# A change to a kernel

A Trainium2 kernel in Tile for eight cores. Each change is traced through the code before it is run; then its result is given, and at the end why.

## The reference

~~~python
import numpy as np
import jax
import jax.numpy as jnp
def _softmax(x, axis=-1):
    return jax.nn.softmax(x, axis=axis)
def _gelu(x):
    return jax.nn.gelu(x, approximate=True)
def _silu(x):
    return jax.nn.silu(x)
def _sigmoid(x):
    return jax.nn.sigmoid(x)
def _layernorm(x, axis=-1, eps=1e-05):
    m = jnp.mean(x, axis=axis, keepdims=True)
    v = jnp.var(x, axis=axis, keepdims=True)
    return (x - m) / jnp.sqrt(v + eps)
def _scatter_add(tgt, idx, src, axis=0):
    return tgt.at[idx].add(src)
def _segment_sum(src, seg, n):
    return jax.ops.segment_sum(src, seg, n)
kernel_name = 'mk_sandwich_d1_jaxref_r4_703b8e'
def setup_float32(seed: int=0):
    np.random.seed(seed)
    _w = jnp.asarray
    def _L0_attn_setup():
        import jax, jax.numpy as jnp
        import numpy as np
        B, L, D_MODEL, D_STATE = (8, 1024, 256, 64)
        key = jax.random.key(0)
        k1, k2, k3, k4 = jax.random.split(key, 4)
        u = jax.random.normal(k1, (B, L, D_MODEL), dtype=jnp.float32)
        A_log = jnp.log(jnp.arange(1, D_STATE + 1, dtype=jnp.float32))
        D = jax.random.normal(k2, (D_MODEL,), dtype=jnp.float32)
        C_re = jax.random.normal(k3, (D_MODEL, D_STATE), dtype=jnp.float32)
        C_im = jax.random.normal(k4, (D_MODEL, D_STATE), dtype=jnp.float32)
        log_dt = jnp.log(jnp.full((D_MODEL,), 0.01, dtype=jnp.float32))
        return {'u': u, 'A_log': A_log, 'D': D, 'C_re': C_re, 'C_im': C_im, 'log_dt': log_dt}
    _L0_attn_in = _L0_attn_setup()
    def _L0_ffn_setup():
        import jax, jax.numpy as jnp
        import numpy as np
        E = 8
        K = 2
        DIM = 256
        DFF = 512
        def _moe(x, Wg, bg, w1, w2):
            B, S, D = x.shape
            t = x.reshape(-1, D)
            logits = t @ Wg.T + bg
            probs = jax.nn.softmax(logits, axis=-1)
            topw, topi = jax.lax.top_k(probs, K)
            topw = topw / jnp.sum(topw, axis=-1, keepdims=True)
            combine = jnp.sum(jax.nn.one_hot(topi, E, dtype=t.dtype) * topw[..., None], axis=1)
            def body(acc, packed):
                w1e, w2e, ce = packed
                h = t @ w1e.T
                gate, up = jnp.split(h, 2, axis=-1)
                a = jax.nn.silu(gate) * up
                o = a @ w2e.T
                return (acc + ce[:, None] * o, None)
            out, _ = jax.lax.scan(body, jnp.zeros_like(t), (w1, w2, combine.T))
            return out.reshape(B, S, D)
        key = jax.random.key(0)
        ks = jax.random.split(key, 5)
        B, S = (4, 512)
        x = jax.random.normal(ks[0], (B, S, DIM), dtype=jnp.float32)
        Wg = jax.random.normal(ks[1], (E, DIM), dtype=jnp.float32) * 0.02
        bg = jax.random.normal(ks[2], (E,), dtype=jnp.float32) * 0.02
        w1 = jax.random.normal(ks[3], (E, DFF, DIM), dtype=jnp.float32) * 0.02
        w2 = jax.random.normal(ks[4], (E, DIM, DFF // 2), dtype=jnp.float32) * 0.02
        return {'x': x, 'Wg': Wg, 'bg': bg, 'w1': w1, 'w2': w2}
    _L0_ffn_in = _L0_ffn_setup()
    _d = {'L0_attn_u': _L0_attn_in['u'], 'L0_attn_A_log': _L0_attn_in['A_log'], 'L0_attn_D': _L0_attn_in['D'], 'L0_attn_C_re': _L0_attn_in['C_re'], 'L0_attn_C_im': _L0_attn_in['C_im'], 'L0_attn_log_dt': _L0_attn_in['log_dt'], 'L0_ffn_Wg': _L0_ffn_in['Wg'], 'L0_ffn_bg': _L0_ffn_in['bg'], 'L0_ffn_w1': _L0_ffn_in['w1'], 'L0_ffn_w2': _L0_ffn_in['w2']}
    _x0 = _d['L0_attn_u']
    _d['L0_attn_u'] = jax.random.normal(jax.random.fold_in(jax.random.key(0), 1), (8, 2048, 256), dtype=_x0.dtype)
    del _x0
    return _d
def reference_float32(L0_attn_u, L0_attn_A_log, L0_attn_D, L0_attn_C_re, L0_attn_C_im, L0_attn_log_dt, L0_ffn_Wg, L0_ffn_bg, L0_ffn_w1, L0_ffn_w2):
    def _L0_attn_ref(u, A_log, D, C_re, C_im, log_dt):
        import jax, jax.numpy as jnp
        import numpy as np
        B, L, D_MODEL, D_STATE = (8, 1024, 256, 64)
        L_ = u.shape[1]
        dt = jnp.exp(log_dt)
        A = -jnp.exp(A_log)
        t = jnp.arange(L_, dtype=u.dtype)
        at = dt[:, None, None] * A[None, None, :] * t[None, :, None]
        K = jnp.einsum('mn,mln->ml', C_re, jnp.exp(at))
        u_f = jnp.fft.rfft(u.transpose(0, 2, 1), n=2 * L_)
        k_f = jnp.fft.rfft(K, n=2 * L_)
        y = jnp.fft.irfft(u_f * k_f, n=2 * L_)[..., :L_]
        return y.transpose(0, 2, 1) + u * D
    def _L0_ffn_ref(x, Wg, bg, w1, w2):
        import jax, jax.numpy as jnp
        import numpy as np
        E = 8
        K = 2
        DIM = 256
        DFF = 512
        def _moe(x, Wg, bg, w1, w2):
            B, S, D = x.shape
            t = x.reshape(-1, D)
            logits = t @ Wg.T + bg
            probs = jax.nn.softmax(logits, axis=-1)
            topw, topi = jax.lax.top_k(probs, K)
            topw = topw / jnp.sum(topw, axis=-1, keepdims=True)
            combine = jnp.sum(jax.nn.one_hot(topi, E, dtype=t.dtype) * topw[..., None], axis=1)
            def body(acc, packed):
                w1e, w2e, ce = packed
                h = t @ w1e.T
                gate, up = jnp.split(h, 2, axis=-1)
                a = jax.nn.silu(gate) * up
                o = a @ w2e.T
                return (acc + ce[:, None] * o, None)
            out, _ = jax.lax.scan(body, jnp.zeros_like(t), (w1, w2, combine.T))
            return out.reshape(B, S, D)
        return _moe(x, Wg, bg, w1, w2)
    x = L0_attn_u
    x = x + _layernorm(_L0_attn_ref(_layernorm(x, axis=-1), L0_attn_A_log, L0_attn_D, L0_attn_C_re, L0_attn_C_im, L0_attn_log_dt), axis=-1)
    x = x + _layernorm(_L0_ffn_ref(_layernorm(x, axis=-1), L0_ffn_Wg, L0_ffn_bg, L0_ffn_w1, L0_ffn_w2), axis=-1)
    return x
_drawn_inputs = setup_float32
def setup_float32(seed=0):
    import zlib
    import numpy as np
    out = dict(_drawn_inputs(seed))
    spreads = {'L0_attn_log_dt': (-4.605170249938965, 0.2)}
    factors = {}
    for name, (base, spread) in spreads.items():
        noise = np.random.default_rng([zlib.crc32(name.encode()), seed]).standard_normal(out[name].shape)
        drawn = base * np.exp(spread * noise) if base else spread * noise
        out[name] = jnp.asarray(drawn.astype(out[name].dtype))
    for name, factor in factors.items():
        out[name] = (out[name] * factor).astype(out[name].dtype)
    return out
def setup_inputs():
    return {k: jnp.asarray(v).astype(jnp.bfloat16) for k, v in setup_float32(0).items()}
def reference(**inputs):
    out = reference_float32(**{k: v.astype(jnp.float32) for k, v in inputs.items()})
    return jax.tree.map(lambda v: v.astype(jnp.bfloat16), out)
~~~

## The kernel

This version passes the check below.

~~~python
import numpy as np
import concourse.bass as bass
import concourse.tile as tile
from concourse import mybir
F32 = mybir.dt.float32
F16 = mybir.dt.float16
BF16 = mybir.dt.bfloat16
ALU = mybir.AluOpType
ACTF = mybir.ActivationFunctionType
AX = mybir.AxisListType
PSUM = bass.MemoryType.PSUM
DRAM = bass.MemoryType.DRAM
GROUPS = [list(range(8))]
P = 128
NCH = 16
MC = 32
NS = 64
EPS = 1e-5
def input_shard_spec():
    ax = ("core_a", "core_b", "hbm")
    return {
        "L0_attn_u": (ax, None, None),
        "L0_attn_D": (ax,),
        "L0_attn_C_re": (ax, None),
        "L0_attn_log_dt": (ax,),
        "L0_ffn_w1": (ax, None, None),
        "L0_ffn_w2": (ax, None, None),
    }
def kernel(tc, ins, outs):
    nc = tc.nc
    out = outs[0]
    u = ins["L0_attn_u"]
    V, S, G, T = nc.vector, nc.scalar, nc.gpsimd, nc.tensor
    from contextlib import ExitStack
    with ExitStack() as es:
        cp = es.enter_context(tc.tile_pool(name="const", bufs=1))
        big = es.enter_context(tc.tile_pool(name="big", bufs=1))
        sm = es.enter_context(tc.tile_pool(name="small", bufs=3))
        wk = es.enter_context(tc.tile_pool(name="work", bufs=3))
        cvs = ExitStack()
        cv = cvs.enter_context(tc.tile_pool(name="conv", bufs=1))
        CW = 128 + 255 + 129 + 1 + 128 + 256
        cst = np.zeros((P, CW), np.float16)
        cst[:, 0:128] = np.eye(P)
        cst[np.arange(P), 128 + 127 - np.arange(P)] = 1.0
        cst[:, 383:512] = np.arange(129)[None, :]
        cst[:, 512] = -(127.0 - np.arange(P))
        cst[0, 513] = 1.0
        cst[0, 641 : 641 + 64] = 1.0
        cst[0, 641 + 128 + 64 : 641 + 256] = 1.0
        cst_t = nc.inline_tensor(cst, name="c_all")
        c16 = cp.tile([P, CW], F16, name="c16")
        xt = big.tile([P, NCH, 256], BF16, name="xt")
        prow = cp.tile([1, 128], BF16, name="prow")
        cd = cp.tile([MC, 2, NS], BF16, name="cd")
        S.dma_start(out=prow[:, 0:64], in_=ins["L0_attn_A_log"][:].rearrange("(o m) -> o m", o=1))
        S.dma_start(out=prow[:, 64:96], in_=ins["L0_attn_log_dt"][:].rearrange("(o m) -> o m", o=1))
        nc.sync.dma_start(out=xt[:, 0:4, :], in_=u[0, 0:512, :].rearrange("(c p) d -> p c d", p=P))
        G.dma_start(out=c16[:], in_=cst_t[:, :])
        S.dma_start(
            out=cd[:], in_=ins["L0_attn_C_re"][:, :].unsqueeze(1).to_broadcast([MC, 2, NS])
        )
        S.dma_start(out=prow[:, 96:128], in_=ins["L0_attn_D"][:].rearrange("(o m) -> o m", o=1))
        for g in range(1, 4):
            nc.sync.dma_start(
                out=xt[:, 4 * g : 4 * g + 4, :],
                in_=u[0, 512 * g : 512 * (g + 1), :].rearrange("(c p) d -> p c d", p=P),
            )
        w1n = cp.tile([P, 4, 256], BF16, name="w1n")
        nc.sync.dma_start(out=w1n[:], in_=ins["L0_ffn_w1"][0].rearrange("(b p) d -> p b d", p=P))
        w2n = cp.tile([P, 2, 256], BF16, name="w2n")
        nc.sync.dma_start(out=w2n[:], in_=ins["L0_ffn_w2"][0].rearrange("(b p) k -> p b k", p=P))
        wgn = cp.tile([8, 256], BF16, name="wgn")
        nc.sync.dma_start(out=wgn[:], in_=ins["L0_ffn_Wg"][:, :])
        bgb = cp.tile([P, 8], BF16, name="bgb")
        nc.sync.dma_start(out=bgb[:], in_=ins["L0_ffn_bg"][:].partition_broadcast(P))
        S.preload_act_table_set("natural_log_exp_and_others")
        idh = c16[:, 0:128]
        jbig = c16[:, 128:383]
        iota = c16[:, 383:512]
        row0 = c16[0:1, 513:641]
        half = [c16[0:1, 641:769], c16[0:1, 769:897]]
        eps_t = cp.tile([P, 1], F32, name="eps_t")
        V.memset(eps_t[:], EPS)
        ones = cp.tile([1, P], BF16, name="ones")
        V.memset(ones[:], 1.0)
        E1 = cv.tile([P, 16, 2, P], F16, name="E1")
        Gz = cv.tile([P, 16, 2, P], F16, name="Gz")
        AQ = cv.tile([P, 16, 8, 16], F32, name="AQ")
        aq = cv.tile([P, 16], F32, name="aq")
        um = cv.tile([P, 8, 17, MC], F16, name="um")
        T0 = cv.tile([P, MC, P], F16, name="T0")
        cnz = cv.tile([P, 16, 2], F16, name="cnz")
        V.memset(um[:, :, 0, :], 0.0)
        V.memset(E1[:, :, 0, 64:128], 0.0)
        V.memset(E1[:, :, 1, 0:64], 0.0)
        V.memset(Gz[64:128, :, 0, :], 0.0)
        V.memset(Gz[0:64, :, 1, :], 0.0)
        V.memset(AQ[:, :, :, 0:1], 0.0)
        V.memset(cnz[:], 0.0)
        def ln_consts(stats, n, want_nmr=True):
            sme = sm.tile([P, n], F32, name="sme")
            V.tensor_tensor(sme[:], stats[:, :, 1], stats[:, :, 4], op=ALU.add)
            dme = sm.tile([P, n], F32, name="dme")
            V.tensor_tensor(dme[:], stats[:, :, 1], stats[:, :, 4], op=ALU.subtract)
            vs = sm.tile([P, n], F32, name="vs")
            V.tensor_tensor(vs[:], stats[:, :, 2], stats[:, :, 5], op=ALU.add)
            d2 = sm.tile([P, n], F32, name="d2")
            V.scalar_tensor_tensor(d2[:], dme[:], 0.25, dme[:], op0=ALU.mult, op1=ALU.mult)
            var = sm.tile([P, n], F32, name="var")
            V.scalar_tensor_tensor(var[:], vs[:], 1.0 / 256, d2[:], op0=ALU.mult, op1=ALU.add)
            return sme, var
        def rstd_act(var, n):
            lv = sm.tile([P, n], F32, name="lv")
            S.activation(lv[:], var[:], ACTF.Ln, bias=eps_t[:])
            rs = sm.tile([P, n], F32, name="rs")
            S.activation(rs[:], lv[:], ACTF.Exp, scale=-0.5)
            return rs
        MAGIC = float(0x5F3759DF)
        def rstd_dve(var, n):
            v = sm.tile([P, n], F32, name="nv")
            V.tensor_scalar(v[:], var[:], EPS, None, op0=ALU.add)
            y = sm.tile([P, n], F32, name="ny")
            V.tensor_scalar(
                y[:].bitcast(mybir.dt.int32), v[:].bitcast(mybir.dt.int32), -0.5, MAGIC, op0=ALU.mult, op1=ALU.add
            )
            for _ in range(3):
                a = sm.tile([P, n], F32, name="na")
                V.scalar_tensor_tensor(a[:], y[:], -0.5, y[:], op0=ALU.mult, op1=ALU.mult)
                b = sm.tile([P, n], F32, name="nb")
                V.tensor_tensor(b[:], a[:], v[:], op=ALU.mult)
                y2 = sm.tile([P, n], F32, name="ny")
                V.scalar_tensor_tensor(y2[:], b[:], 1.5, y[:], op0=ALU.add, op1=ALU.mult)
                y = y2
            return y
        def neg_mean_rstd(sme, rs, n):
            nm = sm.tile([P, n], F32, name="nm%d" % n)
            V.scalar_tensor_tensor(nm[:], sme[:], -0.5, rs[:], op0=ALU.mult, op1=ALU.mult)
            return nm
        ENG = mybir.EngineType
        ms = tc.manual_schedule(engines={ENG.PE, ENG.Activation, ENG.DVE})
        ms.__enter__()
        kp = cvs.enter_context(tc.tile_pool(name="kprep", bufs=1))
        kps_ = ExitStack()
        kpp = kps_.enter_context(tc.tile_pool(name="kps", bufs=1, space=PSUM))
        tpp = kps_.enter_context(tc.tile_pool(name="tpp", bufs=3, space=PSUM))
        pp = kpp.tile([P, 160], F32, name="pp")
        T.matmul(pp[:, 0:96], ones[:], prow[:, 0:96], start=True, stop=True)
        T.matmul(pp[0:64, 96:97], prow[:, 0:64], ones[:, 0:1], start=True, stop=True)
        T.matmul(pp[64:128, 96:97], prow[:, 0:64], ones[:, 0:1], start=True, stop=True)
        for h in range(2):
            T.matmul(
                pp[:, 97:113], half[h], prow[:, 64:96].rearrange("p (q h) -> p h q", h=2)[:, h, :],
                start=(h == 0), stop=(h == 1),
            )
        ep = kp.tile([P, 113], F32, name="ep")
        S.activation(ep[:], pp[:, 0:113], ACTF.Exp)
        lamb, dtb, lamc, dtp = ep[:, 0:64], ep[:, 64:96], ep[:, 96:97], ep[:, 97:113]
        neg = kp.tile([P, 1], F32, name="neg")
        G.tensor_copy(neg[:], c16[:, 512:513])
        idb = cp.tile([P, P], BF16, name="idb")
        G.tensor_copy(idb[:], idh)
        cwp = kpp.tile([P, MC + 16], BF16, name="cwp")
        ctp = cwp[:, 0:MC]
        T.transpose(ctp, cd[:].rearrange("m h n -> m (h n)"), idb[0:MC, 0:MC])
        nld = kp.tile([P, 16], F32, name="nld")
        Z = kp.tile([P, 16, 129], F32, name="Z")
        W = kp.tile([P, 16, 2, NS], F32, name="W")
        xs = cv.tile([P, 8, NCH, MC], F16, name="xs")
        wall = big.tile([P, 8, 1536], BF16, name="wall")
        wsrc = big.tile([P, 1536], BF16, name="wsrc")
        wps = kpp.tile([P, 12, P], BF16, name="wps")
        EX = kp.tile([P, 16, 129], F16, name="EX")
        kth = kp.tile([P, MC], F16, name="kth")
        wgT = cp.tile([P, 2, 8], F16, name="wgT")
        wgp = cwp[:, MC:].rearrange("p (h e) -> p h e", h=2)
        rs_, nm_, sv = {}, {}, {}
        def ln1_stats(g):
            st = sm.tile([P, 4, 6], F32, name="st1")
            for k in range(4):
                V.bn_stats(st[:, k, :], xt[:, 4 * g + k, :])
            sv[g] = ln_consts(st, 4)
        def ln1_rstd(g):
            rs_[g] = rstd_act(sv[g][1], 4)
        def ln1_nm(g):
            nm_[g] = neg_mean_rstd(sv[g][0], rs_[g], 4)
        def ln1_norm(g, k, eng):
            c = 4 * g + k
            dst = xs[:, :, c, :]
            src = xt[:, c, :].rearrange("p (s m) -> p s m", s=8)
            if eng == 0:
                V.tensor_scalar(dst, src, rs_[g][:, k : k + 1], nm_[g][:, k : k + 1], op0=ALU.mult, op1=ALU.add)
            else:
                S.activation(dst, src, ACTF.Identity, scale=rs_[g][:, k : k + 1], bias=nm_[g][:, k : k + 1])
        ln1_stats(0)
        ln1_rstd(0)
        V.tensor_scalar(nld[:], dtp, lamc, -1.0, op0=ALU.mult, op1=ALU.mult)
        G.tensor_tensor(
            Z[:],
            nld[:].unsqueeze(2).to_broadcast([P, 16, 129]),
            iota.unsqueeze(1).to_broadcast([P, 16, 129]),
            op=ALU.mult,
        )
        S.activation(aq[:], nld[:], ACTF.Exp, scale=128.0)
        ctv = ctp.rearrange("p (q h) -> p q h", h=2)
        V.tensor_copy(cnz[0:64, :, 0], ctv[0:64, :, 0])
        V.tensor_copy(cnz[64:128, :, 1], ctv[64:128, :, 1])
        ln1_stats(1)
        ln1_rstd(1)
        ln1_nm(0)
        ln1_norm(0, 0, 0)
        ln1_norm(0, 1, 0)
        ln1_norm(0, 2, 1)
        ln1_norm(0, 3, 1)
        G.tensor_tensor(
            W[:].rearrange("p q h n -> p (q h) n"),
            dtb.unsqueeze(2).to_broadcast([P, MC, NS]),
            lamb.unsqueeze(1).to_broadcast([P, MC, NS]),
            op=ALU.mult,
        )
        for h in range(2):
            for b in range(4):
                T.transpose(wps[:, 4 * h + b, :], w1n[:, b, 128 * h : 128 * h + 128], idb[:])
        for kb in range(2):
            for b in range(2):
                T.transpose(wps[:, 8 + 2 * kb + b, :], w2n[:, b, 128 * kb : 128 * kb + 128], idb[:])
        for h in range(2):
            T.transpose(wgp[:, h, :], wgn[:, 128 * h : 128 * h + 128], idb[0:8, 0:8])
        ln1_stats(2)
        ln1_rstd(2)
        ln1_nm(1)
        ln1_norm(1, 0, 0)
        ln1_norm(1, 1, 0)
        ln1_norm(1, 2, 1)
        ln1_norm(1, 3, 1)
        S.activation(EX[:, 0:8, :], Z[:, 0:8, :], ACTF.Exp)
        ln1_stats(3)
        ln1_rstd(3)
        ln1_nm(2)
        ln1_norm(2, 0, 0)
        ln1_norm(2, 1, 0)
        ln1_norm(2, 2, 0)
        ln1_norm(2, 3, 1)
        S.activation(EX[:, 8:16, :], Z[:, 8:16, :], ACTF.Exp)
        ln1_nm(3)
        ln1_norm(3, 0, 0)
        ln1_norm(3, 1, 0)
        ln1_norm(3, 2, 0)
        ln1_norm(3, 3, 1)
        kps = pp[:, 128:160]
        T.matmul(kps, row0, prow[:, 96:128], start=True, stop=False)
        for q in range(16):
            T.matmul(kps[:, 2 * q : 2 * q + 2], EX[:, q, 0:128], cnz[:, q, :], start=False, stop=(q == 15))
        V.tensor_copy(kth[:], kps)
        V.tensor_copy(wgT[:], wgp)
        S.activation(wsrc[:], wps[:].rearrange("p a b -> p (a b)"), ACTF.Copy)
        S.activation(E1[:, :, 0, 0:64], W[:, :, 0, :], ACTF.Exp, scale=neg[:])
        S.activation(E1[:, :, 1, 64:128], W[:, :, 1, :], ACTF.Exp, scale=neg[:])
        with tc.collective(replica_groups=GROUPS, shared_outs=[um[:], wall[:]], sems=2) as cx:
            i1 = cx.remote_dma_broadcast_einops(
                um[:, :, 1:17, :], xs[:], remote_sem=cx.sems[0], rearrange="R p S c m -> S p R c m"
            )
            i2 = cx.remote_dma_broadcast_einops(
                wall[:], wsrc[:], remote_sem=cx.sems[1], repeat="R p f -> S p R f"
            )
            cx.wait_inc(cx.sems[0], i1, acquire=[um[:]])
            cx.wait_inc(cx.sems[1], i2, acquire=[wall[:]])
        for q in range(16):
            G.tensor_copy(AQ[:, q, :, 1:16], aq[:, q : q + 1].unsqueeze(2).to_broadcast([P, 8, 15]))
        G.tensor_tensor(
            Gz[64:128, :, 1, :], EX[64:128, :, 1:129], cnz[64:128, :, 1:2].to_broadcast([64, 16, P]), op=ALU.mult
        )
        for ib in range(8):
            tps0 = tpp.tile([P, 16, MC], F32, name="tps0")
            for ii in range(16):
                i = 16 * ib + ii
                T.matmul(tps0[:, ii, :], jbig[:, 127 - i : 255 - i], kth[:], start=True, stop=True)
            dst = T0[:, :, 16 * ib : 16 * ib + 16].rearrange("p m i -> p i m")
            if ib % 2 == 0:
                V.tensor_copy(dst, tps0[:])
            else:
                S.activation(dst, tps0[:], ACTF.Copy)
            if ib == 4:
                V.tensor_tensor(
                    Gz[0:64, :, 0, :], EX[0:64, :, 1:129], cnz[0:64, :, 0:1].to_broadcast([64, 16, P]), op=ALU.mult
                )
        kps_.close()
        ys = cv.tile([P, 2, 8, 8, MC], F16, name="ys")
        yr = big.tile([P, 2, 8, 8, MC], F16, name="yr")
        with tc.tile_pool(name="vps", bufs=2, space=PSUM) as vpp, tc.tile_pool(name="yps", bufs=5, space=PSUM) as ypp:
            vt, yt, xt_ = {}, {}, {}
            def conv_v(g):
                vt[g] = vpp.tile([P, 4, P], F32, name="vp")
                for k in range(4):
                    q = 4 * g + k
                    for h in range(2):
                        T.matmul(
                            vt[g][:, k, :], E1[:, q, h, :], um[:, :, 0:16, 2 * q + h], start=(h == 0), stop=(h == 1)
                        )
            def conv_scan(g):
                sx = xt_[g] = wk.tile([P, 4, P], F16, name="sx")
                V.tensor_tensor_scan(
                    sx[:].rearrange("p k t -> p (k t)"),
                    AQ[:, 4 * g : 4 * g + 4].rearrange("p k b c -> p (k b c)"),
                    vt[g][:].rearrange("p k t -> p (k t)"),
                    0.0,
                    op0=ALU.mult,
                    op1=ALU.add,
                )
            def conv_y(g):
                for j in range(2):
                    yp = ypp.tile([P, 4, P], F32, name="yp")
                    for kk in range(4):
                        q, h = 4 * g + 2 * j + kk // 2, kk % 2
                        T.matmul(yp[:, kk, :], T0[:, 2 * q + h, :], um[:, :, 1:17, 2 * q + h], start=True, stop=False)
                        T.matmul(yp[:, kk, :], Gz[:, q, h, :], xt_[g][:, q - 4 * g, :], start=False, stop=True)
                    m0 = 8 * g + 4 * j
                    for cf in range(2):
                        dst = ys[:, cf, :, :, m0 : m0 + 4].rearrange("p b c m -> p m b c")
                        ysrc = yp[:].rearrange("p m (b f c) -> p m b f c", b=8, f=2)[:, :, :, cf, :]
                        if j == 0 or g < 2 or cf == 0:
                            S.activation(dst, ysrc, ACTF.Copy)
                        else:
                            V.tensor_copy(dst, ysrc)
            conv_v(0)
            conv_scan(0)
            conv_v(1)
            conv_scan(1)
            conv_y(0)
            conv_v(2)
            conv_scan(2)
            conv_y(1)
            conv_v(3)
            conv_scan(3)
            conv_y(2)
            conv_y(3)
            with tc.collective(replica_groups=GROUPS, shared_outs=[yr[:]], sems=2) as cx:
                inc = [
                    cx.remote_dma_broadcast_einops(
                        yr[:, pc], ys[:, pc], remote_sem=cx.sems[pc], rearrange="R p S c m -> S p R c m"
                    )
                    for pc in range(2)
                ]
                for pc in range(2):
                    cx.wait_inc(cx.sems[pc], inc[pc], acquire=[yr[:, pc]])
        cvs.close()
        late = es.enter_context(tc.tile_pool(name="late", bufs=1))
        t1 = late.tile([P, NCH, 256], F32, name="t1")
        xT = late.tile([P, 2, 2048], F16, name="xT")
        mine = late.tile([P, NCH, 256], BF16, name="mine")
        cres = cp.tile([P, NCH], F32, name="cres")
        ce = cp.tile([P, NCH, 8], F32, name="ce")
        mh = cp.tile([P, 16], F32, name="mh")
        G.memset(mh[:], -0.5)
        rk = cp.tile([P, 8], F32, name="rk")
        V.tensor_scalar(rk[:], iota[:, 0:8], -1.0, 8.0, op0=ALU.mult, op1=ALU.add)
        ms.__exit__(None, None, None)
        evp = es.enter_context(tc.tile_pool(name="evp", bufs=2))
        hps = es.enter_context(tc.tile_pool(name="hps", bufs=2, space=PSUM))
        ops_ = es.enter_context(tc.tile_pool(name="ops", bufs=2, space=PSUM))
        tps = es.enter_context(tc.tile_pool(name="tps", bufs=1, space=PSUM))
        def stats_(src, n, fast=False):
            st = sm.tile([P, n, 6], F32, name="st%d" % n)
            for k in range(n):
                V.bn_stats(st[:, k, :], src(k))
                yield
            dme = sm.tile([P, n], F32, name="dme%d" % n)
            V.tensor_tensor(dme[:], st[:, :, 1], st[:, :, 4], op=ALU.subtract)
            vs = sm.tile([P, n], F32, name="vs%d" % n)
            V.scalar_tensor_tensor(vs[:], st[:, :, 2], 256.0 * EPS, st[:, :, 5], op0=ALU.add, op1=ALU.add)
            sme = sm.tile([P, n], F32, name="sme%d" % n)
            V.tensor_tensor(sme[:], st[:, :, 1], st[:, :, 4], op=ALU.add)
            yield
            d2 = sm.tile([P, n], F32, name="d2%d" % n)
            V.scalar_tensor_tensor(d2[:], dme[:], 0.25, dme[:], op0=ALU.mult, op1=ALU.mult)
            yield
            var = sm.tile([P, n], F32, name="var%d" % n)
            V.scalar_tensor_tensor(var[:], vs[:], 1.0 / 256, d2[:], op0=ALU.mult, op1=ALU.add)
            rs = sm.tile([P, n], F32, name="rs%d" % n)
            G.tensor_tensor(rs[:], var[:], mh[:, 0:n], op=ALU.pow)
            for _ in range(0 if fast else 4):
                yield
            return sme, rs
        busy = []
        def stage(c0, n, fast):
            fh = c0 // 8
            sme, rs = yield from stats_(lambda k: yr[:, fh, :, (c0 + k) % 8, :], n, fast)
            for k in range(n):
                c = c0 + k
                V.scalar_tensor_tensor(
                    t1[:, c, :].rearrange("p (r m) -> p r m", r=8),
                    yr[:, fh, :, c % 8, :],
                    rs[:, k : k + 1],
                    xt[:, c, :].rearrange("p (r m) -> p r m", r=8),
                    op0=ALU.mult,
                    op1=ALU.add,
                )
                yield
            V.scalar_tensor_tensor(cres[:, c0 : c0 + n], sme[:], -0.5, rs[:], op0=ALU.mult, op1=ALU.mult)
            sme, rs = yield from stats_(lambda k: t1[:, c0 + k, :], n, fast)
            nm = neg_mean_rstd(sme, rs, n)
            yield
            xn = wk.tile([P, 4, 256], F16, name="xn")
            for k in range(n):
                if fast and k % 2:
                    V.tensor_scalar(
                        xn[:, k, :], t1[:, c0 + k, :], rs[:, k : k + 1], nm[:, k : k + 1], op0=ALU.mult, op1=ALU.add
                    )
                else:
                    S.activation(
                        xn[:, k, :], t1[:, c0 + k, :], ACTF.Identity, scale=rs[:, k : k + 1], bias=nm[:, k : k + 1]
                    )
                yield
            for _ in range(3):
                yield
            while busy:
                yield
            busy.append(c0)
            tp = tps.tile([P, 2, 512], F16, name="tp")
            for k in range(n):
                for h in range(2):
                    T.transpose(tp[:, h, 128 * k : 128 * k + 128], xn[:, k, 128 * h : 128 * h + 128], idh)
            for _ in range(3):
                yield
            for h in range(2):
                dst = xT[:, h, 128 * c0 : 128 * (c0 + n)]
                if fast and h:
                    V.tensor_copy(dst, tp[:, h, 0 : 128 * n])
                else:
                    S.activation(dst, tp[:, h, 0 : 128 * n], ACTF.Copy)
                yield
            for _ in range(2):
                yield
            lg = tps.tile([P, 4, 8], F32, name="lg")
            for k in range(n):
                for h in range(2):
                    T.matmul(
                        lg[:, k, :], xT[:, h, 128 * (c0 + k) : 128 * (c0 + k) + 128], wgT[:, h, :],
                        start=(h == 0), stop=(h == 1),
                    )
            for _ in range(3):
                yield
            sh = [P, n, 8]
            l1 = sm.tile(sh, F32, name="l1_%d" % n)
            V.tensor_tensor(l1[:], lg[:, 0:n, :], bgb[:].unsqueeze(1).to_broadcast(sh), op=ALU.add)
            busy.pop()
            yield
            sel, mx = [], []
            for r in range(2):
                m = sm.tile([P, n], F32, name="m%d_%d" % (r, n))
                V.tensor_reduce(m[:], l1[:], axis=AX.X, op=ALU.max)
                yield
                eq = sm.tile(sh, F32, name="eq%d_%d" % (r, n))
                V.tensor_tensor(eq[:], l1[:], m[:].unsqueeze(2).to_broadcast(sh), op=ALU.is_equal)
                yield
                V.tensor_tensor(eq[:], eq[:], rk[:].unsqueeze(1).to_broadcast(sh), op=ALU.mult)
                yield
                fm = sm.tile([P, n], F32, name="fm%d_%d" % (r, n))
                V.tensor_reduce(fm[:], eq[:], axis=AX.X, op=ALU.max)
                yield
                V.tensor_tensor(eq[:], eq[:], fm[:].unsqueeze(2).to_broadcast(sh), op=ALU.is_equal)
                yield
                sel.append(eq)
                mx.append(m)
                if r == 0:
                    l2 = sm.tile(sh, F32, name="l2_%d" % n)
                    V.scalar_tensor_tensor(l2[:], eq[:], -1e30, l1[:], op0=ALU.mult, op1=ALU.add)
                    l1 = l2
                    yield
            df = sm.tile([P, n], F32, name="df_%d" % n)
            V.tensor_tensor(df[:], mx[0][:], mx[1][:], op=ALU.subtract)
            yield
            th = sm.tile([P, n], F32, name="th_%d" % n)
            S.activation(th[:], df[:], ACTF.Tanh, scale=0.5)
            yield
            yield
            dif = sm.tile(sh, F32, name="dif_%d" % n)
            V.tensor_tensor(dif[:], sel[0][:], sel[1][:], op=ALU.subtract)
            sumv = sm.tile(sh, F32, name="sumv_%d" % n)
            V.tensor_tensor(sumv[:], sel[0][:], sel[1][:], op=ALU.add)
            yield
            V.tensor_tensor(dif[:], dif[:], th[:].unsqueeze(2).to_broadcast(sh), op=ALU.mult)
            yield
            V.tensor_tensor(dif[:], dif[:], sumv[:], op=ALU.add)
            yield
            V.tensor_scalar(ce[:, c0 : c0 + n, :], dif[:], 0.5, None, op0=ALU.mult)
            yield
        def finish(c0, n, acc, last):
            sme, rs = yield from stats_(lambda k: acc[:, k, :], n, last)
            nm = neg_mean_rstd(sme, rs, n)
            bb = sm.tile([P, n], F32, name="bb%d" % n)
            V.tensor_tensor(bb[:], nm[:], cres[:, c0 : c0 + n], op=ALU.add)
            yield
            for k in range(n):
                ob = wk.tile([P, 256], F32, name="ob")
                S.activation(ob[:], acc[:, k, :], ACTF.Identity, scale=rs[:, k : k + 1], bias=bb[:, k : k + 1])
                (V if last else G).tensor_tensor(mine[:, c0 + k, :], ob[:], t1[:, c0 + k, :], op=ALU.add)
                yield
            every = evp.tile([P, 8, n, 256], BF16, name="every%d" % n)
            with tc.collective(replica_groups=GROUPS, shared_outs=[every[:]], sems=1) as cx:
                i1 = cx.remote_dma_broadcast_einops(
                    every[:], mine[:, c0 : c0 + n, :], remote_sem=cx.sems[0], repeat="R p c d -> S p R c d"
                )
                cx.wait_inc(cx.sems[0], i1, acquire=[every[:]])
            nb = 8 if n > 1 else 4
            for k in range(n):
                for b in range(0, 8, nb):
                    nc.sync.dma_start(
                        out=out[b : b + nb, 128 * (c0 + k) : 128 * (c0 + k + 1), :].rearrange("b p d -> p b d"),
                        in_=every[:, b : b + nb, k, :],
                    )
            yield
        side = []
        def pull(n):
            for _ in range(n):
                for w in side[:2]:
                    if next(w, 0) == 0:
                        side.remove(w)
        def drain(w):
            while w in side:
                pull(1)
            for _ in w:
                pass
        accs, at = {}, {}
        def w1_step(grp, e):
            c0, n = grp
            nt = 128 * n
            xg = xT[:, :, 128 * c0 : 128 * c0 + nt]
            w1e = wall[:, e, 0:1024].rearrange("p (h f) -> p h f", h=2)
            a = at[(grp, e)] = wk.tile([P, 2, 512], F16, name="a")
            nb = 1 if n == 4 else 2
            for b0 in range(0, 2, nb):
                gp = hps.tile([P, 512], F32, name="gp")
                up = hps.tile([P, 512], F32, name="up")
                for o, dst in ((0, gp), (256, up)):
                    for b in range(b0, b0 + nb):
                        for h in range(2):
                            T.matmul(
                                dst[:, nt * (b - b0) : nt * (b - b0) + nt],
                                w1e[:, h, o + 128 * b : o + 128 * b + 128], xg[:, h, :],
                                start=(h == 0), stop=(h == 1),
                            )
                sg = wk.tile([P, 512], F16, name="sg")
                S.activation(sg[:, 0 : nb * nt], gp[:, 0 : nb * nt], ACTF.Silu)
                V.tensor_tensor(
                    a[:, b0 : b0 + nb, 0:nt],
                    sg[:, 0 : nb * nt].rearrange("p (b t) -> p b t", b=nb),
                    up[:, 0 : nb * nt].rearrange("p (b t) -> p b t", b=nb),
                    op=ALU.mult,
                )
                pull(1)
        def w2_step(grp, e):
            c0, n = grp
            w2e = wall[:, e, 1024:1536].rearrange("p (k d) -> p k d", k=2)
            a = at.pop((grp, e))
            if e == 0:
                accs[grp] = wk.tile([P, n, 256], F32, name="acc%d" % n)
            acc = accs[grp]
            for k0 in range(0, n, 2):
                op = ops_.tile([P, 2, 256], F32, name="op")
                for k in range(k0, min(k0 + 2, n)):
                    for kb in range(2):
                        T.matmul(
                            op[:, k - k0, :], a[:, kb, 128 * k : 128 * k + 128], w2e[:, kb, :],
                            start=(kb == 0), stop=(kb == 1),
                        )
                for k in range(k0, min(k0 + 2, n)):
                    cs = ce[:, c0 + k, e : e + 1]
                    src = op[:, k - k0, :]
                    if k % 2 == 1:
                        if e == 0:
                            S.activation(acc[:, k, :], src, ACTF.Copy, scale=cs)
                        else:
                            oc = wk.tile([P, 256], F32, name="oc")
                            S.activation(oc[:], src, ACTF.Copy, scale=cs)
                            G.tensor_tensor(acc[:, k, :], acc[:, k, :], oc[:], op=ALU.add)
                    elif e == 0:
                        V.tensor_scalar(acc[:, k, :], src, cs, None, op0=ALU.mult)
                    else:
                        V.scalar_tensor_tensor(acc[:, k, :], src, cs, acc[:, k, :], op0=ALU.mult, op1=ALU.add)
                    pull(1)
        groups = [(0, 4), (4, 4), (8, 4), (12, 2), (14, 1), (15, 1)]
        stages = {grp: stage(*grp, i == 0) for i, grp in enumerate(groups)}
        drain(stages[groups[0]])
        side.extend(stages[grp] for grp in groups[1:])
        prev = None
        def second(grp, e):
            w2_step(grp, e)
            if e == 7:
                side.insert(0, finish(*grp, accs.pop(grp), grp == groups[-1]))
        for grp in groups:
            drain(stages[grp])
            for e in range(8):
                w1_step(grp, e)
                if prev is not None:
                    second(*prev)
                prev = (grp, e)
        second(*prev)
        while side:
            drain(side[0])
~~~

## The check

Each version is built for the chip and then run in the instruction-level simulator with its race detector on. The run must end, and the outputs must be finite and agree with the reference within bounds. A version can fail by a data race, a semaphore race, a deadlock, NaN or inf, wrong values, a read of memory that it has not written, or a refusal by the build. The simulator fills memory that was never written with NaN and refuses most reads of bytes that still belong to an earlier tile. Tile gives a tile its slot at its first write; tiles of one tag take their slots in the order in which the code first writes them, while other ready work may be reordered; a deadlock over slots is found when the kernel is built. The race detector takes semaphore waits and drains, with what follows from them, as order. Queue order serves between TensorE's matmuls and transposes, except in the row-tile case below; on another engine it does not order a compute instruction's write after an earlier compute instruction's read, whatever the distance. It also counts as data races, when nothing orders them, two engines on one PSUM bank and 32-partition quadrant, reads included; two matmuls from different row tiles of one tiling mode into one bank and quadrant; and two Pool instructions in which different Q7 cores both read or both write the same 16 partitions, the cores being counted from each operand's start partition. A wait on an engine's compute instruction covers its earlier compute instructions. Most reads of SBUF or PSUM bytes last written under another tensor's name are refused, padding included.

## Change 1, to the kernel above

~~~diff
--- before.py
+++ after.py
@@ -579,7 +579,7 @@
                     else:
                         V.scalar_tensor_tensor(acc[:, k, :], src, cs, acc[:, k, :], op0=ALU.mult, op1=ALU.add)
                     pull(1)
-        groups = [(0, 4), (4, 4), (8, 4), (12, 2), (14, 1), (15, 1)]
+        groups = [(0, 4), (4, 4), (8, 4), (12, 2), (14, 2)]
         stages = {grp: stage(*grp, i == 0) for i, grp in enumerate(groups)}
         drain(stages[groups[0]])
         side.extend(stages[grp] for grp in groups[1:])
~~~

### Trace

1. The diff has one hunk, in `groups`. The entries `(14, 1), (15, 1)` become `(14, 2)`. Six groups become five. This touches every tag built with `%d % n` in `sm`, plus `acc%d` in `wk`, `every%d` in `evp`, the chunk slices 14:16 of `t1`, `xT`, `cres`, `ce`, `mine`, the widths in `w1_step`/`w2_step`, and `grp == groups[-1]`.

2. Coverage: 0–3, 4–7, 8–11, 12–13, 14–15. All sixteen chunks occur once. In `stage(14, 2, False)`, `fh = c0 // 8` is 1 and `(c0 + k) % 8` gives 6 and 7, so `yr[:, 1, :, 6:8, :]` is read inside its 8 chunks. `xT[:, h, 128 * c0 : 128 * (c0 + n)]` is 1792:2048, ending exactly at the tile. `tp[:, h, 0 : 128 * n]` reads 256 columns, and the transposes for k=0,1 wrote all 256. `lg[:, 0:n, :]` reads two rows, both written by the four matmuls. No unwritten bytes are met.

3. `w1_step` with n=2: nt=256, nb=2, one trip b0=0. `dst[:, nt * (b - b0) : ...]` gives 0:256 and 256:512, which fills the 512-column fp32 bank and does not exceed it. The groups within it open and close one after another (`start=(h == 0), stop=(h == 1)`), so a later start's clearing of written-bits, as the Trainium skill's PSUM page describes it, catches no open sum. `sg[:, 0:512]` and `up[:, 0:512]` are both fully written.

4. `w2_step` with n=2: one `op` tile, k=0 and k=1, each 256 columns. k=0 goes to `V`, k=1 to `S.activation` and then `G.tensor_tensor` on `acc` and `oc`, both in SBUF, so Pool sees no PSUM. At e=0 both halves of `acc2` get a first write. `V` and `S` read one bank here; can they collide? They name one tile, and the same-bank pairs of two engines within a tensor are serialized by Tile. No semaphore is hand-written at this place.

5. Slots in `sm`, bufs=3. The `%d` tags for n=2 now serve stages 12 and 14 and finishes 12 and 14. For `rs2`: each stage writes two, each finish one, six in all. Can a tile still be needed after the third newer one is written? In a stage the first `rs` is last read by the `cres` line before the second `stats_` call, so each generator holds one. If stage 14 is paused because a `finish` was put in front, stage 12 adds at most its second tile, so at most one newer tile stands ahead. `drain(stages[(14, 2)])` ends stage 14 before `second` can insert finish 12. Then finish 12 and finish 14 hold one each. `eq0_2`, `eq1_2`, `l1_2`, `dif_2` and the like are written twice against three slots. No cycle can form here.

6. `busy`: could a paused holder block the front generator during build? With `side = [finish, X, Y]` and Y holding, X yields while `finish` runs out; removal brings Y into `side[:2]`. Finishes never test `busy`. The loop ends.

7. `xn` (3 slots) now has five users instead of six. `acc2` has two tiles against three slots. `a` has at most two live, since `second(*prev)` pops the previous one right after the next `w1_step`.

8. `finish(14, 2, acc, True)`: `last` gives `V.tensor_tensor(mine...)` instead of `G`, with `ob` fp32 and `t1` fp32 in SBUF, legal operands. `mine[:, 14:16, :]` is written fully before the broadcast. `every2` has two slots of 8·2·256·2 = 8192 bytes; groups 12 and 14 take one each, so no slot reuse arises. The einops `R p c d` has c=2 on both sides. `nb` is 8, so each k issues one DMA of `out[0:8, ...]` from `every[:, 0:8, k, :]`, shape [128, 8, 256] on both sides.

9. Space: `every1` (2 × 4096 bytes), `acc1` and the n=1 tags disappear; `acc2` and `every2` already existed. The tag `st1` from `ln1_stats` remains with its own shape. PSUM tags are unchanged: four for `gp`/`up`, two for `op`, two for `tp`/`lg`. Every core runs the same sequence, with one collective fewer.

10. Weighing: arithmetic per chunk is unchanged, so values should stay. The riskiest new access is finish 14's broadcast into `every2` while group 12's copy may still be draining to `out`; `evp` with `bufs=2` closes it by giving a separate slot. A pass is forecast, with a small remainder for slot ordering under the scheduler.

Verdict before the run: it passes the check (chance of passing: 92 in 100).

### Result

The version passed the check.

## Why change 1 passed

A near version gave wrong values:

~~~text
AssertionError: relative error 3.945524e-01 > 2e-2
assert 0.39455242558210163 < 0.02
~~~

From that version to this one:

~~~diff
--- before.py
+++ after.py
@@ -580,5 +580,5 @@
                         V.scalar_tensor_tensor(acc[:, k, :], src, cs, acc[:, k, :], op0=ALU.mult, op1=ALU.add)
                     pull(1)
-        groups = [(0, 2), (2, 4), (6, 4), (10, 4), (14, 2)]
+        groups = [(0, 4), (4, 4), (8, 4), (12, 2), (14, 2)]
         stages = {grp: stage(*grp, i == 0) for i, grp in enumerate(groups)}
         drain(stages[groups[0]])
~~~

`stage` takes the half of `yr` once per group: `fh = c0 // 8`. It then reads `yr[:, fh, :, (c0 + k) % 8, :]` and, in the add, `yr[:, fh, :, c % 8, :]`. A group is therefore right only if all its chunks lie in 0–7 or all in 8–15. That rule comes from the code.

The changed line `groups = [(0, 4), (4, 4), (8, 4), (12, 2), (14, 2)]` keeps it: the groups end at 3, 7, 11, 13 and 15. For `(14, 2)`, `fh` is 1 and the indices are 6 and 7. All other users of `n` scale with it: two blocks of 256 tokens fill one 512-column bank in `w1_step`, and the `%d`-named tiles of size 2 already existed.

The near version had `(6, 4)`, chunks 6 to 9. There `fh` is 0 while the last two indices wrap to 0 and 1, so chunks 8 and 9 got the convolution output of chunks 0 and 1. The reads are of written, ordered memory, so only the comparison could object: `relative error 3.945524e-01 > 2e-2`. If that figure is a ratio of norms, which the message does not say, two wrong chunks of 16 scale a per-chunk error by the square root of 2/16, about 0.35, so the per-chunk error would be near 1.1, plausible for unrelated data. That size is an estimate; no run isolates the two chunks.

On a chip. No chip run of this version is shown, and a pass in the simulator leaves that open.

The trace in hindsight. The forecast was right. Step 2 decided it: it lists the ranges 0–3, 4–7, 8–11, 12–13, 14–15 and works out `fh` as 1 with indices 6 and 7, which is the very condition the near version broke. It did not say that a group straddling chunk 8 would be wrong, and step 10 ranked `every2` as the riskiest access instead.

Not one step is false. The recounts hold: six `rs2` writes, 8192 bytes for one `every2` slot, eight PSUM slots in the last part, and one collective fewer.

The pass settles the slot-order doubt left in step 10 for this build.

To carry over. When chunks are regrouped, check for each group that any index computed once from its first chunk, such as `c0 // 8` beside a per-chunk `% 8`, still holds for its last chunk.
